# A change to a kernel

A Trainium2 kernel in Tile for eight cores. Each change is traced through the code before it is run; then its result is given, and at the end why.

## The inputs

From the reference program:

~~~python
kernel_name = 'mk_perceiver_d1_seqx_r4_8a0a61'
~~~

The reference program's inputs, by name, type and shape, before any split over the cores:

~~~text
x: bfloat16 [8, 64, 256]
ctx_1024: bfloat16 [8, 1024, 256]
L0_xattn_Wq: bfloat16 [256, 256]
L0_xattn_Wkv: bfloat16 [32, 256]
L0_xattn_Wc: bfloat16 [256, 256]
L0_attn_wq: bfloat16 [1024, 256]
L0_attn_wk: bfloat16 [1024, 256]
L0_attn_wv: bfloat16 [1024, 256]
L0_attn_wo: bfloat16 [256, 1024]
L0_ffn_rW1: bfloat16 [128, 256]
L0_ffn_rb1: bfloat16 [128]
L0_ffn_ln_g: bfloat16 [128]
L0_ffn_ln_b: bfloat16 [128]
L0_ffn_rW2: bfloat16 [8, 128]
L0_ffn_rb2: bfloat16 [8]
L0_ffn_qW: bfloat16 [8, 256, 256]
L0_ffn_qb: bfloat16 [8, 256]
L0_ffn_kW: bfloat16 [8, 256, 256]
L0_ffn_kb: bfloat16 [8, 256]
L0_ffn_vW: bfloat16 [8, 256, 256]
L0_ffn_vb: bfloat16 [8, 256]
L0_ffn_oW: bfloat16 [8, 256, 256]
L0_ffn_ob: bfloat16 [8, 256]
~~~

## The kernel

This version passes the check below. Lines that stand in the diff are not repeated here, as marked.

~~~python
import numpy as np
import ml_dtypes
import concourse.bass as bass
from concourse import mybir
BF = mybir.dt.bfloat16
F32 = mybir.dt.float32
U16 = mybir.dt.uint16
U32 = mybir.dt.uint32
I32 = mybir.dt.int32
ACT = mybir.ActivationFunctionType
ALU = mybir.AluOpType
AX = mybir.AxisListType
# ... lines 13 to 20 stand in the diff
def _consts():
    p = np.arange(128)[:, None]
    k = np.arange(64)
    two = np.arange(2)[None]
    c128 = np.concatenate([(p // 32) % 2 == two, (p // 16) % 2 == two], axis=1)
    nm = np.where(k[None] > k[:, None], NEG, 0.0)
    tri = np.concatenate([nm, nm.T], axis=1)
    bf = lambda a: a.astype(ml_dtypes.bfloat16)
    return bf(c128), bf(tri)
def kernel(tc, ins, outs):
    nc = tc.nc
    out = outs[0]
    c128, ctri = (nc.inline_tensor(a, name=f"kc{i}") for i, a in enumerate(_consts()))
    from contextlib import ExitStack
    with ExitStack() as st:
        wp = st.enter_context(tc.tile_pool(name="w", bufs=1))
        sp = st.enter_context(tc.tile_pool(name="s", bufs=2))
        pp = st.enter_context(tc.tile_pool(name="pp", bufs=3, space=bass.MemoryType.PSUM))
        po = st.enter_context(tc.tile_pool(name="po", bufs=2, space=bass.MemoryType.PSUM))
        p1 = st.enter_context(tc.tile_pool(name="p1", bufs=1, space=bass.MemoryType.PSUM))
        nc.scalar.preload_act_table_set("natural_log_exp_and_others")
        HF = (slice(0, 64), slice(64, 128))
        xd = wp.tile([64, 256], BF, name="xd")
        nc.sync.dma_start(out=xd[:], in_=ins["x"][0, :, :])
        def tload(name, src, rows, cols):
            t = wp.tile([128, cols // 128, rows], BF, name=name)
            nc.sync.dma_start_transpose(out=t[:], in_=src)
            return t
        Wqn = wp.tile([128, 2, 256], BF, name="Wqn")
        nc.scalar.dma_start(out=Wqn[:], in_=ins["L0_xattn_Wq"].rearrange("(b p) i -> p b i", p=128))
        ctxT = tload("ctxT", ins["ctx_1024"][0, :, :], 1024, 256)
        WkvT = tload("WkvT", ins["L0_xattn_Wkv"][:, :], 32, 256)
        WcT = tload("WcT", ins["L0_xattn_Wc"][:, :], 256, 256)
        wqT = tload("wqT", ins["L0_attn_wq"][:, :], 1024, 256)
        wkT = tload("wkT", ins["L0_attn_wk"][:, :], 1024, 256)
        wvT = tload("wvT", ins["L0_attn_wv"][:, :], 1024, 256)
        woT = tload("woT", ins["L0_attn_wo"][:, :], 256, 1024)
        rW1T = tload("rW1T", ins["L0_ffn_rW1"][:, :], 128, 256)
        eT = []
        for h in range(2):
            d = {}
            for n in ("q", "k", "v", "o"):
                d[n] = tload(f"{n}WT{h}", ins[f"L0_ffn_{n}W"][4 * h:4 * h + 4, :, :].rearrange("e o i -> (e o) i"), 1024, 256)
            for g in range(2):
                eT.append({n: t[:, :, 512 * g:512 * g + 512] for n, t in d.items()})
        dz = wp.tile([128, 128], BF, name="dz")
        nc.vector.memset(dz[:], 0.0)
        epst = wp.tile([128, 1], F32, name="epst")
        nc.vector.memset(epst[:], 1e-5)
        identt = wp.tile([128, 128], BF, name="ident")
        nc.gpsimd.memset(identt[:], 1.0)
        nc.gpsimd.affine_select(identt[:], identt[:], pattern=[[-1, 128]], compare_op=ALU.is_equal, fill=0.0,
                                base=0, channel_multiplier=1)
        ident = identt[:]
        cb = wp.tile([128, 4], BF, name="cb")
        nc.gpsimd.dma_start(out=cb[:], in_=c128[:, :])
        tri = wp.tile([64, 128], BF, name="tri")
        nc.gpsimd.dma_start(out=tri[:], in_=ctri[:, :])
        iota = wp.tile([128, 512], U16, name="iota")
        nc.gpsimd.iota(iota[:], pattern=[[1, 512]], base=0, channel_multiplier=0)
        identf = wp.tile([128, 128], F32, name="identf")
        nc.gpsimd.tensor_copy(identf[:], ident)
        maskq = wp.tile([128, 2, 64], BF, name="maskq")
        nc.gpsimd.tensor_copy(maskq[:], cb[:, 0:2].unsqueeze(2).to_broadcast([128, 2, 64]))
        mask2 = wp.tile([128, 2, 64], BF, name="mask2")
        nc.gpsimd.tensor_copy(mask2[:], cb[:, 2:4].unsqueeze(2).to_broadcast([128, 2, 64]))
        mcol = wp.tile([128, 4], F32, name="mcol")
        nc.gpsimd.tensor_copy(mcol[:], cb[:])
        nshift = wp.tile([128, 1], F32, name="nshift")
# ... lines 90 to 97 stand in the diff
        nc.gpsimd.memset(o32[:], 0.0)
        for par in range(2):
            nc.gpsimd.memset(o32[HF[par], 16 * par:16 * par + 16], 1.0)
        ones = wp.tile([128, 128], BF, name="ones")
        nc.gpsimd.memset(ones[:], 1.0)
        identd = wp.tile([64, 2, 64], BF, name="identd")
        nc.gpsimd.tensor_copy(identd[:], identt[0:64, 0:64].unsqueeze(1).to_broadcast([64, 2, 64]))
        Bt = wp.tile([128, 256], BF, name="Bt")
        nc.gpsimd.memset(Bt[:], 0.0)
        Ct = wp.tile([128, 128], BF, name="Ct")
        nc.gpsimd.memset(Ct[:], 0.0)
        for i, n in enumerate(("qb", "kb", "vb", "ob")):
            nc.gpsimd.dma_start(out=Bt[8 * i:8 * i + 8, :], in_=ins[f"L0_ffn_{n}"][:, :])
        for i, n in enumerate(("rb1", "ln_g", "ln_b")):
# ... lines 112 to 122 stand in the diff
        nc.gpsimd.memset(indr[:], 1.0)
        for rh in range(2):
            nc.gpsimd.affine_select(indr[HF[rh]].rearrange("p i (a k) -> p i a k", a=2), indr[HF[rh]].rearrange("p i (a k) -> p i a k", a=2),
                                    pattern=[[-2, 4], [-1, 2], [0, 64]], compare_op=ALU.is_equal, fill=0.0, base=0, channel_multiplier=1)
        gpad = wp.tile([64, 128], BF, name="gpad")
# ... lines 128 to 135 stand in the diff
        CTf = wp.tile([128, 2], F32, name="CTf")
        def psum(shape, dt=F32):
            return pp.tile(shape, dt, name="proj", tag="proj")
        def obank(shape, dt=F32):
            return po.tile(shape, dt, name="bO", tag="O")
        def sbank():
            return p1.tile([128, 2, 512], F32, name="bB", tag="B")
        def mm(o, l, r, start=False):
            nc.tensor.matmul(o, l, r, start=start, stop=True, skip_group_check=True)
        def layernorm(src, n, P):
            stt = sp.tile([P, 6], F32, name="bst")
            nc.vector.bn_stats(out=stt[:], in_=src)
            ag = sp.tile([P, 2], F32, name="bag")
            nc.vector.bn_aggr(out=ag[:], in_=stt[:])
            r = sp.tile([P, 1], F32, name="rstd")
            nc.scalar.activation(r[:], ag[:, 1:2], ACT.Ln, bias=epst[0:P, :])
            nc.scalar.activation(r[:], r[:], ACT.Exp, scale=-0.5)
            y = sp.tile([P, n], BF, name=f"ln{n}")
            xc = sp.tile([P, n], BF, name=f"xc{n}")
            nc.vector.tensor_scalar(xc[:], src, ag[:, 0:1], None, op0=ALU.subtract)
            nc.vector.tensor_scalar(y[:], xc[:], r[:, 0:1], None, op0=ALU.mult)
            return y
        acc = p1.tile([128, 512], F32, name="acc", tag="acc")
        xs = acc[0:64, 0:256]
        hi = wp.tile([64, 256], F32, name="hi")
# ... lines 161 to 167 stand in the diff
                        mm(dst, dz[:], dz[:], start=True)
            def ln_T(src, name, n=0, dst=None, between=None):
                y = layernorm(src, 256, 64)
                if between:
                    between()
                fill(n, dst)
                ps = obank([128, 2, 64])
                for c in range(2):
                    mm(ps[:, c, :], y[:, c * 128:(c + 1) * 128], ident[0:64, 0:64], start=(c == 0))
                t = wp.tile([128, 2, 64], BF, name=name)
                nc.vector.tensor_copy(t[:], ps[:])
                return t
            def rows_max_T(S, n):
                mp = sp.tile([128, 2, 64], BF, name="mpad")
                nc.vector.memset(mp[:], 0.0)
                nc.vector.tensor_reduce(mp[:, :, 0:n], S[:, :, 0:64 * n].rearrange("p b (a k) -> p b a k", k=64), axis=AX.X, op=ALU.max)
                ps = psum([128, 128])
                mm(ps[:], mp[:].rearrange("p b c -> p (b c)"), nident[:], start=True)
                t = sp.tile([128, 128], BF, name="mT")
# ... lines 187 to 202 stand in the diff
                return l
            mm(acc[:, 256:384], dz[:], dz[:], start=True)
            qp = psum([128, 2, 64])
            qpf = qp[:].rearrange("p a b -> p (a b)")
            xT = ln_T(xd[:], "xT1", 29, qpf)
            if not safe:
                wqp = p1.tile([128, 2, 2, 128], BF, name="bB", tag="B")
                for k in range(2):
                    for b in range(2):
                        nc.tensor.transpose(wqp[:, k, b, :], Wqn[:, b, k * 128:(k + 1) * 128], ident)
                nc.scalar.copy(WqT[:].rearrange("p a b -> p (a b)"), wqp[:].rearrange("p a b c -> p (a b c)"))
            mm(xs, ident[0:64, 0:64], xd[:], start=True)
            fill(6, qpf)
            for c in range(2):
                for k in range(2):
                    mm(qp[:, c, :], WqT[:, k, c * 128:(c + 1) * 128], xT[:, k, :], start=(c == 0 and k == 0))
            qpT = wp.tile([128, 2, 64], BF, name="qpT")
            nc.vector.tensor_copy(qpT[:], qp[:])
            Qx = wp.tile([128, 2, 2, 64], BF, name="Qx")
            nc.vector.tensor_tensor(Qx[:], qpT[:].unsqueeze(2).to_broadcast([128, 2, 2, 64]),
                                    maskq[:].unsqueeze(1).to_broadcast([128, 2, 2, 64]), op=ALU.mult)
            sc = psum([128, 512])
            fill(4, sc[:, 0:128])
            for c in range(2):
                for h in range(2):
                    mm(sc[HF[h], :], qpT[:, c, :], ctxT[:, c, h * 512:(h + 1) * 512], start=(c == 0))
            mkv = psum([128, 8, 32])
# ... lines 230 to 239 stand in the diff
            nc.vector.max_index(out=ix8[:], in_max=mx8[:], in_values=sc[:])
            wps = psum([128, 2, 64])
            fill(6, wps[:].rearrange("p a b -> p (a b)"))
# ... lines 243 to 248 stand in the diff
            nc.vector.tensor_scalar(oh[:], iota[:], ixf[:, 0:1], None, op0=ALU.is_equal)
            win = wp.tile([128, 2, 64], BF, name="win")
            nc.vector.tensor_tensor(win[:, 0, :], wps[:, 0, :], w1s[:], op=ALU.is_ge)
            nc.vector.tensor_tensor(win[:, 1, :], wps[:, 0, :], w1s[:], op=ALU.is_lt)
            mk = psum([128, 128])
            fill(10, mk[:])
            ohp = obank([128, 4, 128], BF)
            for i in range(4):
                nc.tensor.transpose(ohp[:, i, :], oh[:, i * 128:(i + 1) * 128], ident)
            ohT = wp.tile([128, 4, 128], BF, name="ohT")
            nc.vector.tensor_tensor(ohT[:], ohp[:], win[:].rearrange("p a b -> p (a b)").unsqueeze(1).to_broadcast([128, 4, 128]), op=ALU.mult)
            fill(7, mk[:])
            for i in range(8):
                mm(mk[:, 0:64], mkr[:, i].rearrange("p a b -> p (a b)"), ohT[:, i % 4, HF[i // 4]], start=(i == 0))
            mv = psum([128, 16])
            for i in range(8):
                for par in range(2):
                    mm(mv[HF[par], :], ohT[:, i % 4, HF[i // 4]], mvs[:, i, :], start=(i == 0))
            K2x = wp.tile([128, 2, 64], BF, name="K2x")
            nc.vector.tensor_tensor(K2x[:], mk[:, 0:64].unsqueeze(1).to_broadcast([128, 2, 64]), mask2[:], op=ALU.mult)
            for par in range(2):
                nc.scalar.copy(V2x[HF[par], par, :], mv[HF[par], :])
            if safe:
                S = sbank()
                for c in range(2):
                    for rh in range(2):
                        mm(S[:, rh, c * 128:(c + 1) * 128], Qx[HF[rh], c], K2x[HF[rh]], start=(c == 0))
                mT = rows_max_T(S, 4)
            O = obank([128, 512])
            ST = sbank()
            for rh in range(2):
                mm(ST[:, rh, 0:256], K2x[HF[rh]], Qx[HF[rh]], start=True)
            if safe:
                for c in range(2):
                    for rh in range(2):
                        mm(ST[:, rh, c * 128:(c + 1) * 128], indr[HF[rh], c], mT[HF[rh]])
            PT = sp.tile([128, 2, 2, 2, 64], BF, name="PTx")
            expP(PT[:].rearrange("p r a b c -> p r (a b c)"), ST[:, :, 0:256], 0.25)
            fill(9, O[:, 0:128])
            dn = sbank()
            V2xf = V2x[:].rearrange("p a b -> p (a b)")
            for jj in range(4):
                mm(dn[32 * jj:32 * jj + 32, 0, 0:128], o32[:], PT[:, jj // 2, :, jj % 2, :], start=True)
            for jj in range(4):
# ... lines 293 to 299 stand in the diff
            tqf = qkp[0][:, 0:2, :].rearrange("p a b -> p (a b)")
            fill(14, tqf)
            for c in range(2):
                mm(xs, OTx[:, c, :], WcT[:, c, :])
            identd_ = identd[:].rearrange("p a b -> p (a b)")
            def masked(h):
                t = sbank()
                for a in range(2):
                    mm(t[:, a, 0:256], identd_, tri[:, 64 * h:64 * h + 64].unsqueeze(1).to_broadcast([64, 4, 64]), start=True)
                return t
            S2 = []
            xT2 = ln_T(xs, "xT2", 19, tqf, None if safe else (lambda: S2.append(masked(1))))
            fill(4, tqf)
            qkp.append(obank([128, 4, 64]))
            QT = wp.tile([128, 8, 64], BF, name="qT")
            KT = wp.tile([128, 8, 64], BF, name="kT")
            for h in range(2):
                for ty, (W, dst) in enumerate(((wqT, QT), (wkT, KT))):
                    t = qkp[2 * h + ty][:]
                    for j in range(4):
                        for k in range(2):
                            mm(t[:, j, :], W[:, k, (4 * h + j) * 128:(4 * h + j + 1) * 128], xT2[:, k, :], start=(j == 0 and k == 0))
                    if ty == 0:
                        nc.vector.tensor_copy(dst[:, 4 * h:4 * h + 4, :], t)
                    else:
                        nc.scalar.copy(dst[:, 4 * h:4 * h + 4, :], t)
            va = obank([128, 512])
            for k in range(2):
                wv = wvT[:, k, :].rearrange("p (j b a d) -> p j b a d", j=4, b=2, a=2)
                for jp in range(2):
                    mm(va[HF[jp], :], xT2[:, k, :], wv[:, :, jp], start=(k == 0))
            heads = [(j % 2, j // 2, j, a) for j in range(8) for a in range(2)]
            if safe:
                Sa = masked(0)
                for jp, jj, j, a in heads:
                    mm(Sa[HF[jp], a, jj * 64:(jj + 1) * 64], QT[HF[a], j, :], KT[HF[a], j, :])
                mTa = rows_max_T(Sa, 4)
                S2.append(masked(1))
            STa = S2[0]
            for jp, jj, j, a in heads:
                mm(STa[HF[jp], a, jj * 64:(jj + 1) * 64], KT[HF[a], j, :], QT[HF[a], j, :])
            if safe:
                for jp, jj, j, a in heads:
                    mm(STa[HF[jp], a, jj * 64:(jj + 1) * 64], ident[HF[a], 64 * a + jj:64 * a + jj + 1].to_broadcast([64, 64]),
                       mTa[HF[a], 64 * jp:64 * jp + 64])
            PTa = sp.tile([128, 2, 4, 64], BF, name="PTa")
            expP(PTa[:].rearrange("p a b c -> p a (b c)"), STa[:, :, 0:256], 0.125)
            V2a = wp.tile([128, 4, 2, 64], BF, name="V2a")
            nc.vector.tensor_copy(V2a[:].rearrange("p a b c -> p (a b c)"), va[:])
            w = psum([128, 128])
            fill(8, w[:])
            Oa = [obank([128, 256]) for _ in range(2)]
            da = sbank()
            for a in range(2):
                for jp in range(2):
                    mm(da[HF[a], jp, 0:256], ones[HF[jp], 0:64], PTa[HF[jp], a].rearrange("p b c -> p (b c)"), start=True)
            for jj in range(4):
                for a in range(2):
                    for jp in range(2):
                        mm(Oa[jp][HF[a], jj * 64:(jj + 1) * 64], V2a[HF[jp], jj, a, :], PTa[HF[jp], a, jj, :], start=(jj == 0))
            la = sp.tile([128, 2, 256], F32, name="la")
            Ra = sp.tile([128, 2, 256], F32, name="Ra")
            for jp in range(2):
                nc.scalar.activation(la[:, jp, :], da[:, jp, 0:256], ACT.Ln, bias=tiny[:])
# ... lines 364 to 369 stand in the diff
                nc.tensor.transpose(ctp[:], Ct[:], ident)
                nc.scalar.copy(CT[:], ctp[:])
                nc.scalar.copy(CTf[:], ctp[:, 1:3])
            fill(14, w[:])
            for jp in range(2):
                for jj in range(4):
                    mm(xs, OTa[:, jp, jj, :], woT[:, 2 * jj + jp, :])
            P = [dict() for _ in range(4)]
            def bias(dst, ty, g, c, first):
                r = ident[:, 8 * ty + 2 * g:8 * ty + 2 * g + 2].unsqueeze(2).to_broadcast([128, 2, 64])
                mm(dst, Bt[:, c * 128:(c + 1) * 128], r, start=first)
            def projbias(g):
                if g == 0:
                    qk = [psum([128, 2, 2, 64]) for _ in range(2)]
                    P[g]["qk"] = [t[:] for t in qk]
                else:
                    qk = psum([128, 2, 2, 2, 64])
                    P[g]["qk"] = [qk[:, ty] for ty in range(2)]
                for ty in range(2):
                    for c in range(2):
# ... lines 390 to 438 stand in the diff
                gT = sp.tile([128, 64], BF, name="gT")
                nc.scalar.copy(gT[:], gt[:])
                rr["gT"] = gT
            def outbias2():
                mm(xs, rr["gT"][:], Bt[:])
            def projqk(g):
# ... lines 445 to 456 stand in the diff
                nc.vector.tensor_tensor(Q4[:], qv.unsqueeze(2).to_broadcast([128, 4, 2, 64]),
                                        maskq[:].unsqueeze(1).to_broadcast([128, 4, 2, 64]), op=ALU.mult)
                if g:
                    nc.vector.tensor_tensor(K2[:], kv.unsqueeze(2).to_broadcast([128, 4, 2, 64]),
                                            mask2[:].unsqueeze(1).to_broadcast([128, 4, 2, 64]), op=ALU.mult)
                else:
                    for a in range(2):
                        nc.scalar.activation(K2[:, :, a, :], kv, ACT.Copy, scale=mcol[:, 2 + a:3 + a])
                P[g].update(Q4=Q4, K2=K2)
            def projv(g):
                W = eT[g]
                v = obank([128, 2, 128]) if g == 0 else psum([128, 2, 128])
                Bv = Bt[:].rearrange("p (j a d) -> p j a d", j=8, a=2)
                for e in range(2):
                    idx = 16 + 2 * g + e
                    wv = [W["v"][:, k, e * 256:(e + 1) * 256].rearrange("p (j a d) -> p j a d", j=8, a=2) for k in range(2)]
                    for par in range(2):
                        mm(v[HF[par], e, :], ident[:, idx:idx + 1].to_broadcast([128, 64]), Bv[:, :, par, :], start=(e == 0))
# ... lines 475 to 489 stand in the diff
                    for ec in range(4):
                        for rh in range(2):
                            mm(S[:, rh, ec * 128:(ec + 1) * 128], Q4[HF[rh], ec], K2[HF[rh], ec], start=(ec == 0))
                    mT = rows_max_T(S, 8)
                ST = sbank()
                for ec in range(4):
                    for rh in range(2):
                        mm(ST[:, rh, ec * 128:(ec + 1) * 128], K2[HF[rh], ec], Q4[HF[rh], ec], start=(ec == 0))
                if safe:
# ... lines 499 to 606 stand in the diff
            finish()
        with tc.collective(replica_groups=[list(range(8))], shared_outs=[every[:]], sems=1) as cc:
            (recv,) = cc.sems
            cc.remote_dma_broadcast_einops(every[:], mine[:], remote_sem=recv, repeat="R p f -> S p R f")
            cc.wait_inc(recv, 16, acquire=[every[:]])
        nc.sync.dma_start(out=out[:, :, :].rearrange("r p f -> p r f"), in_=every[:])
~~~

## The check

Each version is built for the chip and then run in the instruction-level simulator with its race detector on. The run must end, and the outputs must be finite and agree with the reference within bounds. A version can fail by a data race, a semaphore race, a deadlock, NaN or inf, wrong values, a read of memory that it has not written, or a refusal by the build. The simulator fills memory that was never written with NaN and refuses most reads of bytes that still belong to an earlier tile. Tile gives a tile its slot at its first write; tiles of one tag take their slots in the order in which the code first writes them, while other ready work may be reordered; a deadlock over slots is found when the kernel is built. The race detector takes semaphore waits and drains, with what follows from them, as order. Queue order serves between TensorE's matmuls and transposes, except in the row-tile case below; on another engine it does not order a compute instruction's write after an earlier compute instruction's read, whatever the distance. It also counts as data races, when nothing orders them, two engines on one PSUM bank and 32-partition quadrant, reads included; two matmuls from different row tiles of one tiling mode into one bank and quadrant; and two Pool instructions in which different Q7 cores both read or both write the same 16 partitions, the cores being counted from each operand's start partition. A wait on an engine's compute instruction covers its earlier compute instructions. Most reads of SBUF or PSUM bytes last written under another tensor's name are refused, padding included.

## Change 1, to the kernel above

~~~diff
--- before.py
+++ after.py
@@ -13,8 +13,10 @@
 ENG = mybir.EngineType
 NEG = -1.0e30
 SHIFT = 24.0
-MAX_SUM = 1.0e18
-MAX_RSUM = 1.0e16
+MAX_P = 1.0e17
+MAX_R = 1.0e16
+MIN_REC, MAX_REC = 1.0e-25, 1.0e25
+NCHECK = 64 + 64
 def input_shard_spec():
     b = ("core_a", "core_b", "hbm")
     return {"x": (b, None, None), "ctx_1024": (b, None, None)}
@@ -90,8 +92,13 @@
         nc.gpsimd.memset(nshift[:], -SHIFT)
         tiny = wp.tile([128, 1], F32, name="tiny")
         nc.gpsimd.memset(tiny[:], 2.0 ** -63)
-        stt = wp.tile([128, 2, 16], F32, name="stt")
-        nc.gpsimd.memset(stt[:], 0.0)
+        ext = wp.tile([128, 2, 32], F32, name="ext")
+        nc.gpsimd.memset(ext[:], 0.0)
+        lim = wp.tile([128, 2, 32], F32, name="lim")
+        nc.gpsimd.memset(lim[:, 0], MAX_P)
+        nc.gpsimd.memset(lim[:, 1], MAX_R)
+        recs = wp.tile([128, 4, 16], F32, name="recs")
+        gcol = wp.tile([128, 4], F32, name="gcol")
         V2x = wp.tile([128, 2, 16], BF, name="V2x")
         nc.gpsimd.memset(V2x[:], 0.0)
         o32 = wp.tile([128, 32], BF, name="o32")
@@ -112,11 +119,8 @@
             nc.gpsimd.dma_start(out=Ct[i:i + 1, :], in_=ins[f"L0_ffn_{n}"][None, :])
         nc.gpsimd.dma_start(out=Ct[3:4, 0:8], in_=ins["L0_ffn_rb2"][None, :])
         nc.gpsimd.dma_start(out=Ct[8:16, :], in_=ins["L0_ffn_rW2"][:, :])
-        i8 = wp.tile([64, 8], U32, name="i8")
-        nc.gpsimd.tensor_copy(i8[:], iota[0:64, 0:8])
-        limits = wp.tile([128, 2], BF, name="limits")
-        nc.gpsimd.memset(limits[:, 0:1], 1.0 / MAX_SUM)
-        nc.gpsimd.memset(limits[:, 1:2], 1.0 / MAX_RSUM)
+        i8 = wp.tile([128, 8], U32, name="i8")
+        nc.gpsimd.tensor_copy(i8[:], iota[:, 0:8])
         nident = wp.tile([128, 128], BF, name="nident")
         nc.gpsimd.tensor_scalar(nident[:], ident, -1.0, None, op0=ALU.mult)
         indr = wp.tile([128, 4, 128], BF, name="indr")
@@ -128,8 +132,10 @@
         nc.gpsimd.memset(gpad[:], 0.0)
         V2e = []
         for i in range(2):
-            t = wp.tile([128, 2, 8, 2, 16], BF, name=f"V2e{i}")
+            t = wp.tile([128, 2, 8, 2, 17], BF, name=f"V2e{i}")
             nc.gpsimd.memset(t[:], 0.0)
+            for par in range(2):
+                nc.gpsimd.memset(t[HF[par], :, :, par, 16:17], 1.0)
             V2e.append(t)
         WqT = wp.tile([128, 2, 256], BF, name="WqT")
         CT = wp.tile([128, 128], BF, name="CT")
@@ -161,7 +167,6 @@
         mine = wp.tile([64, 256], BF, name="mine")
         every = wp.tile([64, 8, 256], BF, name="every")
         def forward(safe):
-            cnt = {"P": 0, "R": 0}
             def fill(n, dst):
                 if not safe:
                     for i in range(n):
@@ -187,16 +192,18 @@
                 nc.vector.tensor_copy(t[:], ps[:])
                 return t
             def expP(o, i, scale):
+                nc.scalar.activation(o, i, ACT.Exp, scale=scale, bias=0.0 if safe else nshift[:])
+            def expR(o, i):
+                nc.scalar.activation(o, i, ACT.Exp, scale=-1.0)
+            def check(kind, t, n):
                 if safe:
-                    nc.scalar.activation(o, i, ACT.Exp, scale=scale)
-                else:
-                    k = cnt["P"]
-                    cnt["P"] += 1
-                    nc.scalar.activation(o, i, ACT.Exp, scale=scale, bias=nshift[:], accum_out=stt[:, 0, k:k + 1])
-            def expR(o, i):
-                k = cnt["R"]
-                cnt["R"] += 1
-                nc.scalar.activation(o, i, ACT.Exp, scale=-1.0, accum_out=None if safe else stt[:, 1, k:k + 1])
+                    return
+                while n > 32:
+                    n //= 2
+                    u = sp.tile([128, n], t.dtype, name=f"fold{kind}_{n}")
+                    nc.gpsimd.tensor_tensor(u[:], t[:, 0:n], t[:, n:2 * n], op=ALU.max)
+                    t = u[:]
+                nc.gpsimd.tensor_tensor(ext[:, kind], ext[:, kind], t, op=ALU.max)
             def lnden(shape, den):
                 l = sp.tile(shape, F32, name="lnden")
                 nc.scalar.activation(l[:], den, ACT.Ln, bias=tiny[:])
@@ -230,10 +237,6 @@
             for i in range(8):
                 for c in range(2):
                     mm(mkv[:, i, :], ctxT[:, c, i * 128:(i + 1) * 128], WkvT[:, c, :], start=(i == 0 and c == 0))
-            mkr = wp.tile([128, 8, 8, 16], BF, name="mkr")
-            nc.scalar.copy(mkr[:], mkv[:, :, 0:16].unsqueeze(2).to_broadcast([128, 8, 8, 16]))
-            mvs = wp.tile([128, 8, 16], BF, name="mvs")
-            nc.scalar.copy(mvs[:], mkv[:, :, 16:32])
             mx8 = sp.tile([128, 8], F32, name="mx8")
             nc.vector.max(out=mx8[:], in_=sc[:])
             ix8 = sp.tile([128, 8], U32, name="ix8")
@@ -243,6 +246,10 @@
             nc.tensor.transpose(wps[:].rearrange("p a b -> p (a b)"), mx8[:, 0:1].to_broadcast([128, 128]), identf[:])
             w1s = sp.tile([128, 64], F32, name="w1s")
             nc.scalar.copy(w1s[:], wps[:, 1, :])
+            mkr = wp.tile([128, 8, 8, 16], BF, name="mkr")
+            nc.scalar.copy(mkr[:], mkv[:, :, 0:16].unsqueeze(2).to_broadcast([128, 8, 8, 16]))
+            mvs = wp.tile([128, 8, 16], BF, name="mvs")
+            nc.scalar.copy(mvs[:], mkv[:, :, 16:32])
             ixf = sp.tile([128, 1], F32, name="ixf")
             nc.vector.tensor_copy(ixf[:], ix8[:, 0:1])
             oh = wp.tile([128, 512], BF, name="oh")
@@ -293,7 +300,9 @@
                 mm(O[32 * jj:32 * jj + 32, 0:128], V2xf, PT[:, jj // 2, :, jj % 2, :], start=True)
             l = lnden([128, 128], dn[:, 0, 0:128])
             R = sp.tile([128, 128], F32, name="rdenx")
+            check(0, PT[:].rearrange("p r a b c -> p (r a b c)"), 512)
             expR(R[:], l[:])
+            check(1, R[:], 128)
             OTx = wp.tile([128, 2, 64], BF, name="OTx")
             nc.vector.tensor_tensor(OTx[:].rearrange("p a b -> p (a b)"), O[:, 0:128], R[:], op=ALU.mult)
             qkp = [psum([128, 4, 64]) for _ in range(3)]
@@ -364,6 +373,9 @@
             OTa = wp.tile([128, 2, 4, 64], BF, name="OTa")
             for jp in range(2):
                 expR(Ra[:, jp, :], la[:, jp, :])
+                if jp:
+                    check(0, PTa[:].rearrange("p a b c -> p (a b c)"), 512)
+                    check(1, Ra[:].rearrange("p a b -> p (a b)"), 512)
                 nc.vector.tensor_tensor(OTa[:, jp].rearrange("p b c -> p (b c)"), Oa[jp][:], Ra[:, jp, :], op=ALU.mult)
             if not safe:
                 ctp = psum([128, 128], BF)
@@ -390,49 +402,53 @@
                         bias(P[g]["qk"][ty][:, :, c, :], ty, g, c, c == 0 and (g == 0 or ty == 0))
             xT3 = ln_T(xs, "xT3", 20, w[:], lambda: projbias(0))
             fill(3, w[:])
-            G = wp.tile([128, 8, 64], F32, name="G")
             rr = {}
             def router1():
                 hp = acc[0:64, 256:384]
                 for k in range(2):
                     mm(hp, xT3[:, k, :], rW1T[:, k, :])
                 mm(hp, ident[:, 0:1].to_broadcast([128, 64]), Ct[:])
-                rr["hs"] = layernorm(hp, 128, 64)
+                rr["hp"] = hp
+            def router_ln():
+                rr["hs"] = layernorm(rr["hp"], 128, 64)
             def router2():
                 mm(acc[:, 384:448], rr["hs"][:], ident[0:64, 0:64])
                 hT = sp.tile([128, 64], BF, name="hT")
                 nc.scalar.activation(hT[:], acc[:, 384:448], ACT.Relu, bias=CTf[:, 1:2], scale=CTf[:, 0:1])
                 rr["hT"] = hT
             def router3():
-                lp = acc[0:64, 448:456]
-                mm(lp, rr["hT"][:], CT[:, 8:16])
-                mm(lp, ident[:, 3:4].to_broadcast([128, 64]), Ct[:, 0:8])
-                l8 = sp.tile([64, 8], F32, name="l8")
+                lp = acc[:, 448:456]
+                for h in range(2):
+                    mm(lp[HF[h]], rr["hT"][:], CT[:, 8:16])
+                for h in range(2):
+                    mm(lp[HF[h]], ident[:, 3:4].to_broadcast([128, 64]), Ct[:, 0:8])
+                rr["lp"] = lp
+            def router_gates():
+                lp = rr["lp"]
+                l8 = sp.tile([128, 8], F32, name="l8")
                 nc.vector.max(out=l8[:], in_=lp)
-                dl = sp.tile([64, 1], F32, name="dl")
+                dl = sp.tile([128, 1], F32, name="dl")
                 nc.vector.tensor_tensor(dl[:], l8[:, 1:2], l8[:, 0:1], op=ALU.subtract)
-                e2 = sp.tile([64, 1], F32, name="e2")
+                e2 = sp.tile([128, 1], F32, name="e2")
                 nc.scalar.activation(e2[:], dl[:], ACT.Exp)
-                li = sp.tile([64, 8], U32, name="li")
+                li = sp.tile([128, 8], U32, name="li")
                 nc.vector.max_index(out=li[:], in_max=l8[:], in_values=lp)
-                m2 = sp.tile([64, 2, 8], F32, name="m2")
-                nc.vector.tensor_tensor(m2[:], i8[:].unsqueeze(1).to_broadcast([64, 2, 8]),
-                                        li[:, 0:2].unsqueeze(2).to_broadcast([64, 2, 8]), op=ALU.is_equal)
-                ed = sp.tile([64, 1], F32, name="ed")
+                m2 = sp.tile([128, 2, 8], F32, name="m2")
+                nc.vector.tensor_tensor(m2[:], i8[:].unsqueeze(1).to_broadcast([128, 2, 8]),
+                                        li[:, 0:2].unsqueeze(2).to_broadcast([128, 2, 8]), op=ALU.is_equal)
+                ed = sp.tile([128, 1], F32, name="ed")
                 nc.vector.tensor_scalar(ed[:], e2[:], 1.0, None, op0=ALU.add)
-                w1 = sp.tile([64, 1], F32, name="w1")
+                w1 = sp.tile([128, 1], F32, name="w1")
                 nc.vector.reciprocal(w1[:], ed[:])
-                g2 = sp.tile([64, 8], F32, name="g2")
+                g2 = sp.tile([128, 8], F32, name="g2")
                 nc.vector.scalar_tensor_tensor(g2[:], m2[:, 1, :], e2[:, 0:1], m2[:, 0, :], op0=ALU.mult, op1=ALU.add)
-                gates = sp.tile([64, 8], BF, name="gates")
+                gates = sp.tile([128, 8], F32, name="gates")
                 nc.vector.tensor_scalar(gates[:], g2[:], w1[:, 0:1], None, op0=ALU.mult)
-                nc.vector.tensor_copy(gpad[:, 24:32], gates[:])
-                rr["gates"] = gates
-            def router4():
-                Gp = psum([128, 8, 64])
-                for e in range(8):
-                    mm(Gp[:, e, :], rr["gates"][:, e:e + 1].to_broadcast([64, 128]), ident[0:64, 0:64], start=(e == 0))
-                nc.scalar.copy(G[:], Gp[:])
+                ge = gates[:].rearrange("p (g e) -> p g e", e=2)
+                eng = nc.vector if safe else nc.gpsimd
+                for h in range(2):
+                    eng.tensor_copy(gcol[HF[h]], ge[HF[h], :, h])
+                eng.tensor_copy(gpad[:, 24:32], gates[0:64])
             def outbias():
                 gt = psum([128, 64])
                 mm(gt[:], gpad[:], ident[0:64, 0:64], start=True)
@@ -445,12 +461,13 @@
                 W = eT[g]
                 if g:
                     projbias(g)
-                q, k_ = P[g]["qk"]
                 for ty, n in enumerate("qk"):
                     for e in range(2):
                         for c in range(2):
                             for k in range(2):
                                 mm(P[g]["qk"][ty][:, e, c, :], W[n][:, k, e * 256 + c * 128:e * 256 + (c + 1) * 128], xT3[:, k, :])
+            def maskqk(g):
+                q, k_ = P[g]["qk"]
                 Q4 = sp.tile([128, 4, 2, 64], BF, name="Q4")
                 K2 = sp.tile([128, 4, 2, 64], BF, name="K2")
                 qv, kv = (t.rearrange("p e c t -> p (e c) t") for t in (q, k_))
@@ -475,15 +492,14 @@
                     for k in range(2):
                         for par in range(2):
                             mm(v[HF[par], e, :], xT3[:, k, :], wv[k][:, :, par, :])
+                P[g]["v"] = v
+            def copyv(g):
                 V2 = V2e[g % 2]
-                vv = v[:].rearrange("p e (j d) -> p e j d", j=8)
+                vv = P[g]["v"][:].rearrange("p e (j d) -> p e j d", j=8)
                 for par in range(2):
-                    if g == 0:
-                        nc.vector.tensor_copy(V2[HF[par], :, :, par, :], vv[HF[par]])
-                    else:
-                        nc.scalar.copy(V2[HF[par], :, :, par, :], vv[HF[par]])
+                    nc.scalar.copy(V2[HF[par], :, :, par, 0:16], vv[HF[par]])
                 P[g]["V2"] = V2
-            def probs(g):
+            def scores(g):
                 Q4, K2 = P[g]["Q4"], P[g]["K2"]
                 if safe:
                     S = sbank()
@@ -499,108 +515,139 @@
                     for ec in range(4):
                         for rh in range(2):
                             mm(ST[:, rh, ec * 128:(ec + 1) * 128], indr[HF[rh], ec], mT[HF[rh]])
+                P[g]["ST"] = ST
+            def probs(g):
+                ST = P[g]["ST"]
                 PT = sp.tile([128, 2, 4, 2, 64], BF, name="PT")
                 expP(PT[:].rearrange("p r a b c -> p (r a b c)"), ST[:].rearrange("p a b -> p (a b)"), 0.25)
                 P[g]["PT"] = PT
             def pv(g):
                 V2, PT = P[g]["V2"], P[g]["PT"]
-                O = obank([128, 2, 256])
-                for jj in range(4):
-                    mm(O[32 * jj:32 * jj + 32, 1, :], o32[:], PT[:, jj // 2, :, jj % 2, :], start=True)
-                for ec in range(4):
+                O = obank([128, 8, 34])
+                for c in range(2):
                     for jj in range(4):
-                        mm(O[32 * jj:32 * jj + 32, 0, ec * 64:(ec + 1) * 64],
-                           V2[:, ec // 2, (ec % 2) * 4 + jj].rearrange("p a b -> p (a b)"), PT[:, jj // 2, ec, jj % 2, :])
+                        for e in range(2):
+                            mm(O[HF[e], 4 * c + jj, :], PT[:, jj // 2, 2 * e + c, jj % 2, :],
+                               V2[:, e, 4 * c + jj].rearrange("p a b -> p (a b)"), start=(c == 0 and jj == 0))
                 P[g]["O"] = O
-            def post(g):
-                O = P[g]["O"]
-                Gg = G[:, 2 * g:2 * g + 2, :].unsqueeze(2).to_broadcast([128, 2, 2, 64])
-                OT = sp.tile([128, 4, 64], BF, name="OT")
-                OTf = OT[:].rearrange("p a b -> p (a b)")
-                l = lnden([128, 256], O[:, 1, :])
-                R = sp.tile([128, 256], F32, name="rden")
-                if g < 3 or safe:
-                    expR(R[:], l[:])
-                    RG = sp.tile([128, 2, 2, 64], F32, name="RG")
-                    (nc.vector if safe else nc.gpsimd).tensor_tensor(RG[:], R[:].rearrange("p (e c q) -> p e c q", e=2, c=2), Gg, op=ALU.mult)
-                    nc.vector.tensor_tensor(OTf, O[:, 0, :], RG[:].rearrange("p a b c -> p (a b c)"), op=ALU.mult)
+            def norm(g):
+                O = P[g]["O"][:].rearrange("p j (a d) -> p (j a) d", a=2)
+                rec = recs[:, g, :]
+                nc.vector.reciprocal(rec, O[:, :, 16])
+                ON = sp.tile([128, 16, 16], BF, name="ON")
+                parts = 2 if g == 3 else 1
+                for i in range(parts):
+                    hs = slice(16 // parts * i, 16 // parts * (i + 1))
+                    nc.vector.scalar_tensor_tensor(ON[:, hs], O[:, hs, 0:16], gcol[:, g:g + 1],
+                                                   rec[:, hs].unsqueeze(2).to_broadcast([128, 16 // parts, 16]), op0=ALU.mult, op1=ALU.mult)
+                P[g]["ON"] = ON
+            def transp(g):
+                ON = P[g]["ON"][:].rearrange("p j d -> p (j d)")
+                if g == 3:
+                    tp = [obank([128, 128], BF)[:], psum([128, 128], BF)[:]]
                 else:
-                    OG = sp.tile([128, 2, 2, 64], F32, name="OG")
-                    nc.vector.tensor_tensor(OG[:], O[:, 0, :].rearrange("p (e c q) -> p e c q", e=2, c=2), Gg, op=ALU.mult)
-                    OGf = OG[:].rearrange("p a b c -> p (a b c)")
-                    for e in range(2):
-                        cs = slice(128 * e, 128 * e + 128)
-                        expR(R[:, cs], l[:, cs])
-                        nc.vector.tensor_tensor(OTf[:, cs], OGf[:, cs], R[:, cs], op=ALU.mult)
+                    t = obank([128, 2, 128], BF)
+                    tp = [t[:, c] for c in range(2)]
+                    P[g]["tp"] = t
+                for c in range(2):
+                    nc.tensor.transpose(tp[c], ON[:, c * 128:(c + 1) * 128], ident)
+                P[g]["tpc"] = tp
+            def copyo(g):
+                OT = sp.tile([128, 2, 2, 64], BF, name="OT")
+                if g == 3:
+                    nc.scalar.copy(OT[:, 0].rearrange("p e q -> p (e q)"), P[g]["tpc"][0])
+                    nc.vector.tensor_copy(OT[:, 1].rearrange("p e q -> p (e q)"), P[g]["tpc"][1])
+                else:
+                    nc.scalar.copy(OT[:].rearrange("p c e q -> p c (e q)"), P[g]["tp"][:])
                 P[g]["OT"] = OT
             def outp(g):
-                for ec in range(4):
-                    e, c = ec // 2, ec % 2
-                    mm(acc[HF[c if g < 3 else 0], 0:256], P[g]["OT"][:, ec, :], eT[g]["o"][:, c, e * 256:(e + 1) * 256])
+                for c in range(2):
+                    for e in range(2):
+                        mm(acc[HF[c if g < 3 else 0], 0:256], P[g]["OT"][:, c, e, :], eT[g]["o"][:, c, e * 256:(e + 1) * 256])
             if safe:
                 router1()
+                router_ln()
                 router2()
                 router3()
-                router4()
+                router_gates()
                 outbias()
                 outbias2()
                 for g in range(4):
-                    projqk(g)
-                    projv(g)
-                    probs(g)
-                    pv(g)
-                    post(g)
-                    outp(g)
+                    for f in (projqk, maskqk, projv, copyv, scores, probs, pv, norm, transp, copyo, outp):
+                        f(g)
                 nc.scalar.copy(hi[:], acc[64:128, 0:256])
                 return
             router1()
             projqk(0)
             projv(0)
+            maskqk(0)
             projqk(1)
+            copyv(0)
+            router_ln()
+            scores(0)
+            probs(0)
+            maskqk(1)
             router2()
-            probs(0)
+            projv(1)
             router3()
-            projv(1)
             projqk(2)
+            copyv(1)
+            scores(1)
+            router_gates()
+            probs(1)
             pv(0)
-            probs(1)
-            router4()
-            post(0)
+            maskqk(2)
+            norm(0)
+            projqk(3)
             projv(2)
-            projqk(3)
+            copyv(2)
+            transp(0)
+            copyo(0)
+            scores(2)
+            probs(2)
             pv(1)
-            probs(2)
-            post(1)
+            maskqk(3)
+            norm(1)
             outp(0)
+            outbias()
             projv(3)
-            outbias()
+            copyv(3)
+            transp(1)
+            copyo(1)
+            scores(3)
+            probs(3)
             pv(2)
-            probs(3)
-            post(2)
+            norm(2)
             outp(1)
             outbias2()
             w = psum([128, 128])
-            fill(14, w[:])
+            fill(6, w[:])
+            transp(2)
+            copyo(2)
             pv(3)
             outp(2)
-            post(3)
+            norm(3)
             nc.scalar.copy(hi[:], acc[64:128, 0:256])
-            sums = wp.tile([128, 2], BF, name="sums")
-            with nc.allow_low_precision("a coarse check"):
-                nc.vector.tensor_reduce(sums[:], stt[:], axis=AX.X, op=ALU.add)
-            ck = psum([1, 1])
-            fill(4, w[:])
-            for i in range(2):
-                mm(ck[:], sums[:, i:i + 1], limits[:, i:i + 1], start=(i == 0))
-            nc.vector.tensor_scalar(good[:], ck[:], 1.0, None, op0=ALU.is_le)
+            transp(3)
+            copyo(3)
+            oks = sp.tile([128, NCHECK], BF, name="oks")
+            nc.gpsimd.tensor_tensor(oks[:, 0:64], ext[:].rearrange("p a b -> p (a b)"), lim[:].rearrange("p a b -> p (a b)"), op=ALU.is_le)
+            recf = recs[:].rearrange("p g j -> p (g j)")
+            clamped = sp.tile([128, 64], F32, name="clamped")
+            nc.gpsimd.tensor_scalar(clamped[:], recf, MAX_REC, MIN_REC, op0=ALU.min, op1=ALU.max)
+            nc.gpsimd.tensor_tensor(oks[:, 64:], clamped[:], recf, op=ALU.is_equal)
             outp(3)
+            ck = psum([1, NCHECK])
+            mm(ck[:], ones[:, 0:1], oks[:], start=True)
+            with nc.allow_low_precision("a count"):
+                nc.vector.tensor_reduce(good[:], ck[:], axis=AX.X, op=ALU.add)
         def finish():
             nc.vector.tensor_tensor(mine[:], xs, hi[:], op=ALU.add)
         good = wp.tile([1, 1], I32, name="good")
-        with tc.manual_schedule(engines={ENG.PE, ENG.Pool}):
+        with tc.manual_schedule(engines={ENG.PE, ENG.Pool, ENG.DVE, ENG.Activation}):
             forward(False)
-        ok = nc.values_load(good[0:1, 0:1], engines=[ENG.PE, ENG.DVE, ENG.Activation], min_val=0, max_val=1)
-        with tc.If(ok > 0) as checked:
+        ok = nc.values_load(good[0:1, 0:1], engines=[ENG.PE, ENG.DVE, ENG.Activation], min_val=0, max_val=128 * NCHECK)
+        with tc.If(ok > 128 * NCHECK - 1) as checked:
             finish()
         with checked.Else():
             forward(True)
~~~

### Trace

1. The hunks in order.
 - Constants: `MAX_P`, `MAX_R`, `MIN_REC, MAX_REC`, `NCHECK = 128`.
 - Set-up: `stt` is replaced by `ext`, `lim` [128,2,32], `recs` [128,4,16] and `gcol` [128,4]; `i8` grows to 128 rows; `limits` goes.
 - `V2e` widens to 17 columns, with ones in column 16.
 - `expP`/`expR` lose `accum_out`; `check` folds maxima on Pool.
 - `mkr`/`mvs` copies move below `w1s`.
 - Checks are added to the cross and self attention.
 - Router: split up, `lp` on 128 partitions, gates into `gcol`, and `G` goes.
 - Experts: split into stages, queries on partitions, PE transposes back.
 - Final count into `good`; the manual schedule covers four engines; the `If` threshold changes.

2. `check`, by hand. For `PT` n=512: folds 256, 128, 64, 32 in `PT`'s dtype, then `ext[:, 0]` [128,32] against [128,32]. For `R`, n=128: 64, 32. For `Ra`: 256 to 32. Tags `fold{kind}_{n}` are used at most twice with two slots. All operands are SBUF, legal for Pool, and start at partition 0, so each Q7 core keeps its 16 partitions. `ext` is memset before its first read.

3. Do the Pool accesses starting at partition 64 race? `nc.gpsimd.memset(t[HF[par], :, :, par, 16:17], 1.0)` with par=1 has cores 0 to 3 rewriting what cores 4 to 7 zeroed. The Trainium skill's GPSIMD page says program order does not order those cores and a wait on the first instruction does. This is a plain overlapping write to one tile, which Tile tracks and serves with a semaphore. `gcol[HF[h]]` has only two writers, on disjoint halves. `gates` is read by cores 0 to 3 on rows 0 to 63 twice, the same cores, and once on rows 64 to 127. `gpad` is 64 rows from partition 0 in both writes. Nothing here is left unordered.

4. The moved `mkr`/`mvs` copies. Tag "proj" has three slots: `sc`, `mkv`, `wps`, then `mk` and `mv`. `sc` ends at `max_index`, and `mkv` ends at the `mvs` copy. Both are written in the code before `mk` and `mv`. With ACT in code order, `w1s` waits only for the `wps` transpose, which precedes it. `mkr` is first read in the later `mk` loop.

5. Router. `lp = acc[:, 448:456]` now needs rows 64 to 127. The opening `mm(acc[:, 256:384], dz[:], dz[:], start=True)` clears the bank's bits on all four quadrants and sets only columns 256 to 383. The later `xs` start clears quadrants 0 and 1 alone. So columns 448 to 455 are clear in every quadrant: the first matmul of each half overwrites and the bias adds. `max` and `max_index` read fully written rows. `i8` is filled for 128 rows. Each instruction has one PSUM tensor.
 `gcol[HF[h]] = ge[HF[h], :, h]` gives row (e,q), column g the gate of expert 2g+e, and `gpad` takes rows 0 to 63. In the safe branch `eng` is DVE and `check` returns, so no Pool work enters the `If`, whose register is loaded on PE, DVE and Activation only.

6. `pv`. `O` is [128,8,34] fp32, 1088 bytes, one bank. Stationary `PT[...]` is [128,64], moving V2 is 34 columns. The first trip, c=0, jj=0, e=0, starts on quadrants 0 and 1; e=1 starts on 2 and 3. Later trips address fresh columns with clear bits and overwrite: the last is c=1, jj=3, e=1, columns 238 to 271. K is 128 throughout, so there is one row tile.
 V2 rows of half par hold values in block par and a one in that block's column 16; the other block is zero. Thus columns 16 and 33 are the denominators of the two heads. `copyv` writes only `0:16`, so the ones last when `V2e[g % 2]` is used again. All 34 columns are initialised.

7. `norm` and `transp`. `"p j (a d) -> p (j a) d"` has steps 34 and 17, which merge. The reciprocal reads column 16; `scalar_tensor_tensor` has one PSUM tensor, an fp32 pointer scalar and SBUF `rec`. ON column 128c+32jj+16a+d equals the feature order of the earlier layout, `(ec % 2) * 4 + jj`. Transposing gives [feature, (e,q)]; `OT[:, c, e, :]` meets `o[:, c, e*256...]`. PSUM bf16 comes only from transposes, in even aligned runs. For g=3 ACT and DVE read different banks.

8. Could the code-order schedule deadlock over slots? Tag "O": the LN tile, v0, O0, tp0, O1, tp1, O2, tp2, O3, then the last transpose. O1 needs O0, finished at `norm(0)`; tp1 needs tp0, finished at `copyo(0)`; O2 needs O1 after `norm(1)`; tp2 needs tp1; O3 needs O2 after `norm(2)`; the last needs tp2, read by `copyo(2)`. All precede.
 Tag "proj": w, qk, qk; then qk1 takes `w` after its last fill, v1 and qk2 take the first two after `maskqk(0)`, qk3 after `maskqk(1)`, v2 after `copyv(1)`, gt after `maskqk(2)`, v3 after `maskqk(3)`/`copyv(2)`, then w, tp, ck. Tag "B": each `scores` follows the previous `probs`.
 SBUF pairs: `maskqk(2)` follows `scores(0)`; `probs(2)` follows `pv(0)`; `probs(3)` follows `pv(1)`; `copyo(2)` follows `outp(0)`; `norm(2)` follows `transp(0)`. `copyv(2)` follows `pv(0)` and `copyv(3)` follows `pv(1)`. Every wait looks back in code order, so no cycle forms.

9. The accumulator `acc`. `outp(0..2)` writes both halves; columns 0:256 of quadrants 2 and 3 start clear, so the first write overwrites. `hi` is copied after `outp(2)`, and `outp(3)` goes only to rows 0 to 63. `outbias2` comes after `outbias`. `router_ln` reads `hp` before anything rewrites it.

10. The count. `oks` [128,128] is filled in two halves by Pool; `ck` is [1,128], each 128 when all hold; their sum is 16384, exact in fp32, written to int32 inside `allow_low_precision`. `max_val` is 16384 and the branch asks above 16383. `recs` is complete after `norm(3)`. Denominators near 64·e^-24 would give reciprocals near 4e8, inside 1e-25 to 1e25. A failed check would run the safe branch, where `ST` has maxima subtracted and denominators are at least about one.

11. Space. Added: folds, about 6 KiB in all, `ON`, `recs`. Removed: `G`, `RG`, `OG`, `rden`. The net change is small and the total is not summed here.

12. Weighing: no fault is found. The riskiest new access is the PSUM read of `O[:, :, 16]`, closed by the ones memset into `V2e` and the `0:16` bound in `copyv`. The int32 reduce and the Pool compares carry a little builder risk. The forecast is a pass.

Verdict before the run: it passes the check (chance of passing: 82 in 100).

### Result

The version was refused by the build.

~~~text
AssertionError: tensor_tensor on nc.gpsimd: max with in0 dt.bfloat16, in1 dt.bfloat16 and out dt.bfloat16 has no Pool-engine datapath: with a floating-point out the Pool engine runs only pow, or add, subtract and mult on floating-point inputs (neuron-cc: NCC_IBIR766 "the Pool engine only supports pow/add/subtract/mult for float TensorTensor", or NCC_IXCG966 / NCC_IXCG083 when in0 is a 32- or 64-bit integer); use nc.vector.tensor_tensor
~~~

## Trying a fix

The build refuses a `tensor_tensor` on Pool whose op is `max`, with bf16 inputs and output. The first such call is the first fold in `check`: the cross attention passes `PT`, which is bf16, with `n` = 512, so `u` takes `t.dtype` and the Pool line asks for the maximum of two 256-column halves. The change's Pool lines in `check` set this off. Pool has no datapath for that: in a `tensor_tensor` with a floating-point output it runs only pow, or add, subtract and mult on floating-point inputs. The same slip stands in the fold into `ext`, in the `ALU.is_le` that fills `oks[:, 0:64]` and in the `ALU.is_equal` that fills the rest. A repair that keeps these `tensor_tensor` ops needs an engine that has maximum and comparison. DVE does, reads the same SBUF tiles, and keeps both the maxima and the limits; Pool sums would change what is tested. The min and max clamp feeding the comparison moves with them.

~~~diff
--- before.py
+++ after.py
@@ -202,7 +202,7 @@
                     n //= 2
                     u = sp.tile([128, n], t.dtype, name=f"fold{kind}_{n}")
-                    nc.gpsimd.tensor_tensor(u[:], t[:, 0:n], t[:, n:2 * n], op=ALU.max)
+                    nc.vector.tensor_tensor(u[:], t[:, 0:n], t[:, n:2 * n], op=ALU.max)
                     t = u[:]
-                nc.gpsimd.tensor_tensor(ext[:, kind], ext[:, kind], t, op=ALU.max)
+                nc.vector.tensor_tensor(ext[:, kind], ext[:, kind], t, op=ALU.max)
             def lnden(shape, den):
                 l = sp.tile(shape, F32, name="lnden")
@@ -632,9 +632,9 @@
             copyo(3)
             oks = sp.tile([128, NCHECK], BF, name="oks")
-            nc.gpsimd.tensor_tensor(oks[:, 0:64], ext[:].rearrange("p a b -> p (a b)"), lim[:].rearrange("p a b -> p (a b)"), op=ALU.is_le)
+            nc.vector.tensor_tensor(oks[:, 0:64], ext[:].rearrange("p a b -> p (a b)"), lim[:].rearrange("p a b -> p (a b)"), op=ALU.is_le)
             recf = recs[:].rearrange("p g j -> p (g j)")
             clamped = sp.tile([128, 64], F32, name="clamped")
-            nc.gpsimd.tensor_scalar(clamped[:], recf, MAX_REC, MIN_REC, op0=ALU.min, op1=ALU.max)
-            nc.gpsimd.tensor_tensor(oks[:, 64:], clamped[:], recf, op=ALU.is_equal)
+            nc.vector.tensor_scalar(clamped[:], recf, MAX_REC, MIN_REC, op0=ALU.min, op1=ALU.max)
+            nc.vector.tensor_tensor(oks[:, 64:], clamped[:], recf, op=ALU.is_equal)
             outp(3)
             ck = psum([1, NCHECK])
~~~

All five calls now run on DVE, where the kernel already uses `is_equal`, `is_ge` and `max`, so this refusal should go. No tile or slot count changes, every operand starts at partition 0, and each moved call reads only results that the code produces earlier, so code order on DVE forms no cycle. The remaining risk is a fault the refusal hid: the int32 reduction into `good`, the new expert layout, or the SBUF total. A pass is more likely than not. Chance of passing: 77 in 100.

The patched version passed the check.

The pass confirms that DVE accepts the folds and comparisons and that the refusal hid no second fault in the check; the patched version was not run on a chip. The patch cures the fault and keeps the maxima and limits. It gives up Pool as their engine. No run shows that the moved clamp needed moving. For the folds, another place to mend is the op: `ALU.add` on Pool, which would bound sums instead. The two comparisons with a bf16 output would still be refused there.

## Why change 1 failed

The deciding rule is the message's: the Pool engine has a `tensor_tensor` datapath for only some ops once the output is floating-point, whatever memory the operands lie in. Before the change, the expert line on `nc.gpsimd` used `ALU.mult`, which is allowed, and the limits were tested on sums that the scalar engine accumulated. The skill's GPSIMD page recommends VectorE for elementwise add, mul and max; on a float-output `max` the message goes further and refuses Pool.

On a chip. The build refuses this version, so no program exists and nothing reaches a chip.

The trace in hindsight. Step 2 went wrong. "All operands are SBUF, legal for Pool" tested memory, start partition and slots, but never the pair of op and dtype on that engine. Step 10 did the same with "`oks` [128,128] is filled in two halves by Pool", passing over `is_le` and `is_equal` in `tensor_tensor`. Step 12 then named "the Pool compares" as "a little builder risk" without following them, and did not name `max`.

The printed code gave a reason to look: the one printed Pool `tensor_tensor` line before the change used `mult`, so among the printed lines `max` and the comparisons were new there.

Step 8's list of "proj" tiles also omits `ctp`, allocated between `w` and the first `qk`. The patched version leaves the order of that tag's tiles unchanged and passes, so the omission hid no deadlock.

To carry over. When a change moves two-tensor arithmetic to the Pool engine, check each op together with its input and output dtypes: per the message, a float-output `tensor_tensor` there takes only pow, or add, subtract and mult on floating-point inputs, so `max` and comparisons are refused.
